# A change to a kernel

A Trainium2 kernel in Tile for eight cores. Each change is traced through the code before it is run; then its result is given, and at the end why.

## The inputs

From the reference program:

~~~python
kernel_name = 'mk_conv_preact_d1_conv_nchw128_cfd58e'
_drawn_inputs = setup_float32
def setup_float32(seed: int = 0):
    np.random.seed(seed)
    _w = jnp.asarray
    def _rec_inputs():
        import jax
        import jax.numpy as jnp
        _gk = jax.random.key(0)
        x = -0.0003929 + 0.9999 * jax.random.normal(jax.random.fold_in(_gk, 1), (2, 128, 256, 256), jnp.float32)
        return x
    x = _rec_inputs()
    def _L0_conv_setup():
        import jax, jax.numpy as jnp
        import numpy as np
        BS = 4
        NH = 8
        DH = 32
        DIN = 128
        DOUT = 128
        H = 256
        W = 256
        B = 2
        key = jax.random.key(0)
        k1, k2, k3 = jax.random.split(key, 3)
        x = jax.random.normal(k1, (B, DIN, H, W), jnp.float32)
        w_in = jax.random.normal(k2, (3 * NH * DH, DIN), jnp.float32) * 0.05
        b_in = jnp.full((3 * NH * DH,), 0.01, jnp.float32)
        w_out = jax.random.normal(k3, (DOUT, NH * DH), jnp.float32) * 0.05
        b_out = jnp.full((DOUT,), 0.01, jnp.float32)
        d = jnp.abs(jnp.arange(4 * BS, dtype=jnp.float32) - 2 * BS) ** 2.0
        vals = 1.0 / 16.0 * (d[:, None] + d[None, :]).reshape(-1)
        pce = jnp.tile(vals[None, :], (NH, 1)).astype(jnp.float32)
        return {'x': x, 'w_in': w_in, 'b_in': b_in, 'w_out': w_out, 'b_out': b_out, 'pce': pce}
    _L0_conv_all = _L0_conv_setup()
    _L0_conv_in = {k: v for k, v in _L0_conv_all.items() if k in ('w_in', 'b_in', 'w_out', 'b_out', 'pce', )}
    del _L0_conv_all
    return {
        "x": x,
        "L0_conv_w_in": _L0_conv_in["w_in"],
        "L0_conv_b_in": _L0_conv_in["b_in"],
        "L0_conv_w_out": _L0_conv_in["w_out"],
        "L0_conv_b_out": _L0_conv_in["b_out"],
        "L0_conv_pce": _L0_conv_in["pce"],
    }
def setup_float32(seed=0):
    import zlib
    import numpy as np
    out = dict(_drawn_inputs(seed))
    spreads = {'L0_conv_b_in': (0.009999999776482582, 0.2), 'L0_conv_b_out': (0.009999999776482582, 0.2)}
    factors = {}
    for name, (base, spread) in spreads.items():
        noise = np.random.default_rng([zlib.crc32(name.encode()), seed]).standard_normal(out[name].shape)
        drawn = base * np.exp(spread * noise) if base else spread * noise
        out[name] = jnp.asarray(drawn.astype(out[name].dtype))
    for name, factor in factors.items():
        out[name] = (out[name] * factor).astype(out[name].dtype)
    return out
def setup_inputs():
    return {k: jnp.asarray(v).astype(jnp.bfloat16) for k, v in setup_float32(0).items()}
~~~

## The kernel

This version passes the check below.

~~~python
import numpy as np
import ml_dtypes
import concourse.bass as bass
from concourse import mybir
from concourse.replica_groups import get_cc_xor_peer_info
BF = mybir.dt.bfloat16
F32 = mybir.dt.float32
ACT = mybir.ActivationFunctionType
ALU = mybir.AluOpType
AX = mybir.AxisListType
NBF = ml_dtypes.bfloat16
POOL = mybir.EngineType.Pool
def input_shard_spec():
    return {}
def tables():
    ident = np.eye(128, dtype=np.float32)
    ones = np.zeros((128, 32), np.float32)
    for p in range(128):
        ones[p, p // 16] = 1.0
    sel = np.zeros((128, 2, 128), np.float32)
    for s in range(4):
        for a in range(8):
            sel[32 * s + a, a // 4, 32 * (a % 4):32 * (a % 4) + 32] = 1.0
    grp = np.zeros((128, 128), np.float32)
    for p in range(128):
        grp[p, 4 * (p // 4):4 * (p // 4) + 4] = 1.0
    valid = np.full((1, 264, 264), -1e30, np.float32)
    valid[:, 4:260, 4:260] = 0.0
    core = np.zeros((8, 128, 16), np.float32)
    for r in range(8):
        core[r, :, 8] = float(r != 0)
        core[r, :, 9] = float(r != 7)
    return ident, ones, sel, grp, core, valid
def slow_path(tc, ins, out, xpad, vmap, cbf, grp_d):
    nc = tc.nc
    x, w_in, b_in = ins["x"], ins["L0_conv_w_in"], ins["L0_conv_b_in"]
    w_out, b_out, pce = ins["L0_conv_w_out"], ins["L0_conv_b_out"], ins["L0_conv_pce"]
    QS = 1.0 / float(np.sqrt(32.0))
    with (
        tc.sbuf_pool(name="slowsb", bufs=1) as cp,
        tc.psum_pool(name="slowps", bufs=1) as pp,
    ):
        wraw = cp.tile([128, 6, 128], BF, name="s_wraw")
        nc.sync.dma_start(out=wraw[:], in_=w_in[:, :].rearrange("(n p) c -> p n c", p=128))
        woraw = cp.tile([128, 256], BF, name="s_woraw")
        nc.sync.dma_start(out=woraw[:], in_=w_out[:, :])
        cb = cp.tile([128, 416], BF, name="s_cb")
        nc.sync.dma_start(out=cb[:], in_=cbf[:, :])
        ident = cb[:, 0:128]
        grp = cp.tile([128, 128], F32, name="s_grp")
        nc.sync.dma_start(out=grp[:], in_=grp_d[0, :, 16:144])
        bb = cp.tile([128, 8], BF, name="s_bb")
        nc.sync.dma_start(out=bb[:, 0:6].unsqueeze(2), in_=b_in[:].rearrange("(n p o) -> p n o", p=128, o=1))
        nc.sync.dma_start(out=bb[:, 6:7], in_=b_out[:].rearrange("(p o) -> p o", o=1))
        raw = cp.tile([128, 192], BF, name="s_raw")
        nc.vector.memset(raw[:], 0.0)
        for qr in range(4):
            for qc in range(4):
                p0 = 4 * qr + qc
                src = bass.AP(pce.tensor if hasattr(pce, "tensor") else pce, 68 - 16 * qc - qr, [[256, 8], [1, 188]])
                nc.sync.dma_start(out=raw[p0:128:16, 0:188], in_=src)
        nb = cp.tile([128, 12, 12], F32, name="s_nb")
        nc.vector.tensor_scalar(
            nb[:], raw[:].rearrange("p (c r) -> p r c", r=16)[:, 0:12, :], -1.0, None, op0=ALU.mult
        )
        zt = cp.tile([128, 1056], BF, name="s_zt")
        nc.vector.memset(zt[:], 0.0)
        onerow = cp.tile([128, 128], BF, name="s_one")
        nc.vector.memset(onerow[:], 1.0)
        qbd = cp.tile([128, 2, 128], BF, name="s_qbd")
        nc.vector.memset(qbd[:], 0.0)
        wT = cp.tile([128, 8, 128], BF, name="s_wT")
        for i in range(8):
            tp = pp.tile([128, 128], BF, tag="s_a", name=f"s_tp{i}")
            nc.tensor.transpose(tp[:], wraw[:, i, :] if i < 6 else woraw[:, 128 * (i - 6):128 * (i - 5)], ident)
            nc.vector.tensor_copy(wT[:, i, :], tp[:])
        for b in range(2):
            xp = xpad[b]
            nc.sync.dma_start(out=xp[:, 4:260, 4:260], in_=x[b, :, :, :])
            for r in (0, 260):
                nc.sync.dma_start(out=xp[:, r:r + 4, :], in_=zt[:].rearrange("p (a b) -> p a b", a=4))
                nc.sync.dma_start(out=xp[:, 4:260, r:r + 4], in_=zt[:, 0:1024].rearrange("p (a b) -> p a b", b=4))
            bst = cp.tile([128, 128, 6], F32, tag="s_bst", name=f"s_bst{b}")
            for q in range(8):
                xc = cp.tile([128, 32, 256], BF, tag="s_xc", name=f"s_xc{b}_{q}")
                nc.sync.dma_start(out=xc[:], in_=x[b, :, 32 * q:32 * q + 32, :])
                for k in range(16):
                    nc.vector.bn_stats(bst[:, 16 * q + k, :], xc[:, 2 * k:2 * k + 2, :].rearrange("p a b -> p (a b)"))
            mv = cp.tile([128, 2], F32, tag="s_mv", name=f"s_mv{b}")
            nc.vector.bn_aggr(mv[:], bst[:].rearrange("p a b -> p (a b)"))
            sq = cp.tile([128, 1], F32, tag="s_sq", name=f"s_sq{b}")
            nc.vector.tensor_tensor(sq[:], mv[:, 0:1], mv[:, 0:1], op=ALU.mult)
            nc.vector.tensor_tensor(mv[:, 1:2], mv[:, 1:2], sq[:], op=ALU.add)
            gp = pp.tile([128, 2], F32, tag="s_a", name=f"s_gp{b}")
            nc.tensor.matmul(gp[:], grp[:], mv[:], start=True, stop=True)
            gm = cp.tile([128, 2], F32, tag="s_gm", name=f"s_gm{b}")
            nc.vector.tensor_scalar(gm[:], gp[:], 0.25, None, op0=ALU.mult)
            nc.vector.tensor_tensor(sq[:], gm[:, 0:1], gm[:, 0:1], op=ALU.mult)
            nc.vector.tensor_tensor(gm[:, 1:2], gm[:, 1:2], sq[:], op=ALU.subtract)
            nc.vector.tensor_scalar(gm[:, 1:2], gm[:, 1:2], 0.0, 1e-5, op0=ALU.max, op1=ALU.add)
            rs = cp.tile([128, 1], F32, tag="s_rs", name=f"s_rs{b}")
            nc.scalar.activation(rs[:], gm[:, 1:2], ACT.Ln)
            nc.scalar.activation(rs[:], rs[:], ACT.Exp, scale=-0.5)
            mh = cp.tile([128, 2], BF, tag="s_mh", name=f"s_mh{b}")
            nc.vector.tensor_copy(mh[:, 0:1], gm[:, 0:1])
            nc.vector.tensor_tensor(mh[:, 1:2], gm[:, 0:1], mh[:, 0:1], op=ALU.subtract)
            wS = cp.tile([128, 6, 128], BF, tag="s_wS", name=f"s_wS{b}")
            nc.vector.tensor_scalar(wS[:, 0:2, :], wT[:, 0:2, :], rs[:], QS, op0=ALU.mult, op1=ALU.mult)
            nc.vector.tensor_scalar(wS[:, 2:6, :], wT[:, 2:6, :], rs[:], None, op0=ALU.mult)
            bqv = cp.tile([128, 4], F32, tag="s_bqv", name=f"s_bqv{b}")
            for i, (wi, sc) in enumerate([(0, QS), (1, QS), (4, 1.0), (5, 1.0)]):
                nc.vector.tensor_scalar(bqv[:, i:i + 1], bb[:, wi:wi + 1], sc, None, op0=ALU.mult)
                bp = pp.tile([128, 2], F32, tag="s_a", name=f"s_bp{b}{i}")
                nc.tensor.matmul(bp[:], wS[:, wi, :], mh[:], start=True, stop=True)
                for k in range(2):
                    nc.vector.tensor_tensor(bqv[:, i:i + 1], bqv[:, i:i + 1], bp[:, k:k + 1], op=ALU.subtract)
            bvb = cp.tile([128, 2], BF, tag="s_bvb", name=f"s_bvb{b}")
            nc.vector.tensor_copy(bvb[:], bqv[:, 2:4])
            yb = pp.tile([128, 1], F32, tag="s_a", name=f"s_yb{b}")
            for hg in range(2):
                nc.tensor.matmul(yb[:], wT[:, 6 + hg, :], bvb[:, hg:hg + 1], start=hg == 0, stop=hg == 1)
            bo = cp.tile([128, 1], F32, tag="s_bo", name=f"s_bo{b}")
            nc.vector.tensor_tensor(bo[:], yb[:], bb[:, 6:7], op=ALU.add)
            with tc.For_i(0, 256, 4) as i:
                with tc.For_i(0, 256, 4) as j:
                    xw = cp.tile([128, 12, 12], BF, tag="s_xw", name=f"s_xw{b}")
                    nc.sync.dma_start(out=xw[:], in_=xp[:, bass.ds(i, 12), bass.ds(j, 12)])
                    vm = cp.tile([128, 12, 12], BF, tag="s_vm", name=f"s_vm{b}")
                    nc.sync.dma_start(out=vm[0:1], in_=vmap[0:1, bass.ds(i, 12), bass.ds(j, 12)])
                    xf = xw[:].rearrange("p a b -> p (a b)")
                    xq = xw[:, 4:8, 4:8]
                    kp = pp.tile([128, 2, 144], F32, tag="s_k", name=f"s_kp{b}")
                    qp = pp.tile([128, 2, 16], F32, tag="s_a", name=f"s_qp{b}")
                    for hg in range(2):
                        nc.tensor.matmul(kp[:, hg], wS[:, 2 + hg, :], xf, start=True, stop=True)
                        nc.tensor.matmul(qp[:, hg].rearrange("p (a b) -> p a b", a=4), wS[:, hg, :], xq, start=True, stop=True)
                    kw = cp.tile([128, 2, 144], BF, tag="s_kw", name=f"s_kw{b}")
                    nc.vector.tensor_copy(kw[:], kp[:])
                    for h in range(8):
                        hg, a = divmod(h, 4)
                        pr = slice(32 * a, 32 * a + 32)
                        nc.vector.tensor_scalar(
                            qbd[pr, hg, 16 * h:16 * h + 16], qp[pr, hg, :], bqv[pr, hg:hg + 1], None, op0=ALU.add
                        )
                    sc = pp.tile([128, 144], F32, tag="s_s", name=f"s_sc{b}")
                    nc.tensor.matmul(sc[:], qbd[:, 0, :], kw[:, 0, :], start=True, stop=False)
                    nc.tensor.matmul(sc[:], qbd[:, 1, :], kw[:, 1, :], start=False, stop=False)
                    nc.tensor.matmul(
                        sc[:], onerow[0:1, :], vm[0:1].rearrange("p a b -> p (a b)"), start=False, stop=True
                    )
                    s = cp.tile([128, 144], F32, tag="s_sb", name=f"s_sb{b}")
                    nc.vector.tensor_tensor(s[:], sc[:], nb[:].rearrange("p a b -> p (a b)"), op=ALU.add)
                    mx = cp.tile([128, 2], F32, tag="s_mx", name=f"s_mx{b}")
                    nc.vector.tensor_reduce(mx[:, 0:1], s[:], axis=AX.X, op=ALU.max)
                    nc.vector.tensor_scalar(s[:], s[:], mx[:, 0:1], None, op0=ALU.subtract)
                    p_ = cp.tile([128, 144], F32, tag="s_p", name=f"s_p{b}")
                    nc.scalar.activation(p_[:], s[:], ACT.Exp, accum_out=mx[:, 1:2])
                    nc.vector.reciprocal(mx[:, 1:2], mx[:, 1:2])
                    pb = cp.tile([128, 144], BF, tag="s_pb", name=f"s_pb{b}")
                    nc.vector.tensor_scalar(pb[:], p_[:], mx[:, 1:2], None, op0=ALU.mult)
                    t1 = pp.tile([128, 2, 128], BF, tag="s_t", name=f"s_t{b}")
                    nc.tensor.transpose(t1[:, 0, :], pb[:, 0:128], ident)
                    nc.tensor.transpose(t1[0:16, 1, :], pb[:, 128:144], ident)
                    pT = cp.tile([128, 2, 128], BF, tag="s_pT", name=f"s_pT{b}")
                    nc.vector.tensor_copy(pT[:, 0, :], t1[:, 0, :])
                    nc.vector.tensor_copy(pT[0:16, 1, :], t1[0:16, 1, :])
                    vp = pp.tile([128, 2, 256], F32, tag="s_v", name=f"s_vp{b}")
                    wv = wS[:, 4:6, :].rearrange("p a b -> p (a b)")
                    nc.tensor.matmul(vp[:, 0, :], xf[:, 0:128], wv, start=True, stop=True)
                    nc.tensor.matmul(vp[0:16, 1, :], xf[:, 128:144], wv, start=True, stop=True)
                    vw = cp.tile([128, 2, 256], BF, tag="s_vw", name=f"s_vw{b}")
                    nc.scalar.activation(vw[:, 0, :], vp[:, 0, :], ACT.Copy)
                    nc.scalar.activation(vw[0:16, 1, :], vp[0:16, 1, :], ACT.Copy)
                    op = pp.tile([128, 2, 64], F32, tag="s_o", name=f"s_o{b}")
                    for hg in range(2):
                        f = slice(128 * hg, 128 * hg + 128)
                        c = slice(64 * hg, 64 * hg + 64)
                        nc.tensor.matmul(op[:, hg], vw[:, 0, f], pT[:, 0, c], start=True, stop=False)
                        nc.tensor.matmul(op[:, hg], vw[0:16, 1, f], pT[0:16, 1, c], start=False, stop=True)
                    on = cp.tile([128, 2, 16], BF, tag="s_on", name=f"s_on{b}")
                    for a in range(4):
                        pr = slice(32 * a, 32 * a + 32)
                        nc.vector.tensor_copy(on[pr, :, :], op[pr, :, 16 * a:16 * a + 16])
                    y = pp.tile([128, 4, 4], F32, tag="s_y", name=f"s_y{b}")
                    for hg in range(2):
                        nc.tensor.matmul(
                            y[:].rearrange("p a b -> p (a b)"), wT[:, 6 + hg, :], on[:, hg, :], start=hg == 0, stop=hg == 1
                        )
                    yo = cp.tile([128, 4, 4], BF, tag="s_yo", name=f"s_yo{b}")
                    nc.vector.scalar_tensor_tensor(yo[:], y[:], bo[:], xq, op0=ALU.add, op1=ALU.add)
                    nc.sync.dma_start(out=out[b, :, bass.ds(i, 4), bass.ds(j, 4)], in_=yo[:])
def kernel(tc, ins, outs):
    nc = tc.nc
    x, out = ins["x"], outs[0]
    w_in, b_in = ins["L0_conv_w_in"], ins["L0_conv_b_in"]
    w_out, b_out, pce = ins["L0_conv_w_out"], ins["L0_conv_b_out"], ins["L0_conv_pce"]
    ident_np, ones_np, sel_np, grp_np, core_np, valid_np = tables()
    cbf = nc.inline_tensor(np.concatenate([ident_np, ones_np, sel_np.reshape(128, 256)], 1).astype(NBF), name="cbf")
    core_d = nc.inline_tensor(np.concatenate([core_np, np.broadcast_to(grp_np, (8, 128, 128))], 2), name="core_tab")
    vmap = nc.inline_tensor(valid_np.astype(NBF), name="vmap")
    xpad = [nc.dram_tensor(f"xpad{b}", [128, 264, 264], BF) for b in range(2)]
    land = [nc.dram_tensor(f"landing{i}", [128, 256, 256], BF) for i in range(2)]
    QS = 1.0 / float(np.sqrt(32.0))
    turn = [0]
    def bank():
        turn[0] += 1
        return f"m{turn[0] % 3}"
    keep = tc.sbuf_pool(name="keep", bufs=1)
    verdict = keep.__enter__().tile([1, 1], mybir.dt.int32, name="verdict")
    with (
        tc.sbuf_pool(name="const", bufs=1) as cp,
        tc.sbuf_pool(name="work", bufs=2) as wp,
        tc.psum_pool(name="ps", bufs=1) as pp,
        tc.tile_pool(name="vd", bufs=3, space=bass.MemoryType.DRAM) as dp,
    ):
        nc.scalar.preload_act_table_set("natural_log_exp_and_others")
        SP, PE, AC, DV = (mybir.EngineType.SP, mybir.EngineType.PE, mybir.EngineType.Activation, mybir.EngineType.DVE)
        order = tc.manual_schedule(engines={PE, AC, DV, POOL, SP})
        order.__enter__()
        wraw = cp.tile([128, 6, 128], BF, name="wraw")
        nc.scalar.dma_start(out=wraw[:], in_=w_in[:, :].rearrange("(n p) c -> p n c", p=128))
        woraw = cp.tile([128, 256], BF, name="woraw")
        nc.scalar.dma_start(out=woraw[:], in_=w_out[:, :])
        cb = cp.tile([128, 416], BF, name="cb")
        nc.scalar.dma_start(out=cb[:], in_=cbf[:, :])
        ident, ones, sel = cb[:, 0:128], cb[:, 128:160], cb[:, 160:416].rearrange("p (g d) -> p g d", g=2)
        bb = cp.tile([128, 8], BF, name="bb")
        nc.gpsimd.dma_start(out=bb[:, 0:6].unsqueeze(2), in_=b_in[:].rearrange("(n p o) -> p n o", p=128, o=1))
        nc.gpsimd.dma_start(out=bb[:, 6:7], in_=b_out[:].rearrange("(p o) -> p o", o=1))
        pt = cp.tile([128, 205], BF, name="pt")
        for wa in range(4):
            src = bass.AP(pce.tensor if hasattr(pce, "tensor") else pce, 16 * wa, [[256, 8], [1, 4], [1, 205]])
            nc.gpsimd.dma_start(out=pt[wa:128:4, :], in_=src)
        pid = nc.sync.partition_id()
        xb = [cp.tile([128, 256, 40], BF, name=f"xb{b}") for b in range(2)]
        xv = [t[:, :, :] for t in xb]
        xrow = x.rearrange("b c h w -> b c (h w)")
        def xload(b, row, n):
            nc.sync.dma_start(
                out=xv[b][:, row:row + n, :],
                in_=xrow[b, :, bass.ds(32 * pid + (256 * row - 4), 256 * n)].rearrange("c (h w) -> c h w", w=256)[:, :, 0:40],
            )
        def xload_ends(b):
            for c, n, src in ((4, 32, 32 * pid), (0, 4, 4 * ((63 * pid) // 8)), (36, 4, 4 * (63 - (63 * (7 - pid)) // 8))):
                nc.sync.dma_start(out=xv[b][:, 0:256:255, c:c + n], in_=x[b, :, 0:256:255, bass.ds(src, n)])
        NKB, NVB = 3, 4
        kbd = [cp.tile([128, 2, 40, 4, 16], BF, name=f"kbd{i}") for i in range(NKB)]
        vbd = [cp.tile([128, 40, 128], BF, name=f"vbd{i}") for i in range(NVB)]
        SH = [(0, 2560), (2560, 2560), (5120, 2048), (7168, 1024)]
        spare = [kbd[2][:].rearrange("p g j h k -> p (g j h k)"), vbd[3][:].rearrange("p a b -> p (a b)")]
        share = [spare[q // 2][:, (SH[q][0] % 5120):(SH[q][0] % 5120) + SH[q][1]] for q in range(4)]
        for q in range(4):
            nc.sync.dma_start(out=share[q], in_=xrow[0, :, bass.ds(8192 * pid + SH[q][0], SH[q][1])])
        xload(0, 1, 31)
        xload(0, 32, 32)
        xload_ends(0)
        coret = cp.tile([128, 144], F32, name="coret")
        nc.sync.dma_start(out=coret[:].unsqueeze(1), in_=core_d[bass.ds(pid, 1), :, :].rearrange("a p f -> p a f"))
        corec, grp = coret[:, 0:16], coret[:, 16:144]
        nc.vector.memset(kbd[0][:], 0.0)
        nc.vector.memset(kbd[1][:], 0.0)
        nc.gpsimd.memset(vbd[0][:], 0.0)
        nc.gpsimd.memset(vbd[1][:], 0.0)
        wT = cp.tile([128, 6, 128], BF, name="wT")
        woT = cp.tile([128, 2, 128], BF, name="woT")
        for i in range(8):
            tp = pp.tile([128, 128], BF, tag=bank(), name=f"tp{i}")
            src = wraw[:, i, :] if i < 6 else woraw[:, 128 * (i - 6):128 * (i - 5)]
            nc.tensor.transpose(tp[:], src, ident)
            nc.scalar.activation(wT[:, i, :] if i < 6 else woT[:, i - 6, :], tp[:], ACT.Copy)
        bst = cp.tile([128, 16, 6], F32, name="bst")
        def stat(b, k):
            nc.vector.bn_stats(bst[:, k, :], xv[b][:, 16 * k:16 * k + 16, 4:36])
        def moments(mine, n=16):
            nc.vector.bn_aggr(mine[:], bst[:, 0:n].rearrange("p a b -> p (a b)"))
            nc.vector.tensor_tensor(msq[:], mine[:, 0:1], mine[:, 0:1], op=ALU.mult)
            nc.vector.tensor_tensor(mine[:, 1:2], mine[:, 1:2], msq[:], op=ALU.add)
        asum = cp.tile([128, 2, 6], F32, name="asum")
        junk = wp.tile([128, 512], BF, tag="stg", name="junk")
        nd = na = 0
        for q in range(4):
            for k in range(SH[q][1] // 512):
                part = share[q][:, 512 * k:512 * k + 512]
                if k < (2, 2, 1, 1)[q]:
                    nc.scalar.activation(junk[:], part, ACT.Identity, accum_out=asum[:, 0, na:na + 1])
                    nc.scalar.activation(junk[:], part, ACT.Square, accum_out=asum[:, 1, na:na + 1])
                    na += 1
                else:
                    nc.vector.bn_stats(bst[:, nd, :], part)
                    nd += 1
        ept = cp.tile([128, 205], BF, name="ept")
        nc.scalar.activation(ept[:], pt[:], ACT.Exp, scale=-1.0)
        def warm(k):
            wt = pp.tile([128, 2, 512], F32, tag="s", name="warm")
            for _ in range(k):
                nc.tensor.matmul(wt[:, 0, :], wT[:, 0, :], kbd[0][:].rearrange("p g j h k -> p (g j h k)")[:, 0:512], start=True, stop=True)
        warm(36)
        mine = [cp.tile([128, 2], F32, name=f"mine{b}") for b in range(2)]
        every = [cp.tile([128, 8, 2], F32, name=f"every{b}") for b in range(2)]
        msq = cp.tile([128, 1], F32, name="msq")
        moments(mine[0], 10)
        adev = cp.tile([128, 2], F32, name="adev")
        nc.vector.tensor_reduce(adev[:], asum[:], axis=AX.X, op=ALU.add)
        nc.vector.tensor_scalar(adev[:], adev[:], 1.0 / 8192.0, None, op0=ALU.mult)
        nc.vector.scalar_tensor_tensor(mine[0][:], mine[0][:], 5120.0 / 8192.0, adev[:], op0=ALU.mult, op1=ALU.add)
        with tc.collective(replica_groups=[list(range(8))], shared_outs=[every[0][:]], sems=1) as cc:
            cc.remote_dma_broadcast_einops(every[0][:], mine[0][:], remote_sem=cc.sems[0], repeat="R p f -> S p R f")
            nc.gpsimd.memset(xv[0][:, 64, 0:1], 0.0)
            cc.wait_inc(cc.sems[0], 16, acquire=[every[0][:]])
        for row, n in ((64, 32), (96, 32), (128, 64), (192, 63)):
            xload(0, row, n)
        t2 = cp.tile([128, 3, 3, 4, 4], BF, name="t2")
        ev = ept[:]
        for u in range(3):
            src = bass.AP(ev.tensor, ev.offset + 76 - 4 * u, [list(ev.ap[0]), [64, 3], [-16, 4], [-1, 4]])
            nc.gpsimd.tensor_copy(t2[:, u], src)
        eb = cp.tile([128, 3, 3, 8, 16], BF, name="eb")
        CG = [1, 2, 0]
        for g in range(3):
            for dh in range(3):
                r0 = (CG[g] - dh) % 3
                n = len(range(r0, 8, 3))
                nc.gpsimd.tensor_copy(
                    eb[:, g, :, r0:8:3, :],
                    t2[:, :, dh].rearrange("p u a w -> p u (a w)").unsqueeze(2).to_broadcast([128, 3, n, 16]),
                )
        for k, row in enumerate((0, 7)):
            nc.gpsimd.tensor_scalar(eb[:, 2, :, row, :], eb[:, 2, :, row, :], corec[:, 8 + k:9 + k], None, op0=ALU.mult)
        nc.gpsimd.memset(kbd[2][:], 0.0)
        nc.gpsimd.memset(vbd[2][:], 0.0)
        wl = [(0, QS), (1, QS), (4, 1.0), (5, 1.0)]
        bqvs = [cp.tile([128, 4], F32, name=f"bqv{b}") for b in range(2)]
        wSs = [cp.tile([128, 6, 128], BF, name=f"wS{b}") for b in range(2)]
        mbs = [cp.tile([128, 2], BF, name=f"mb{b}") for b in range(2)]
        bos = [cp.tile([128, 1], F32, name=f"bo{b}") for b in range(2)]
        for b in range(2):
            for i, (wi, sc) in enumerate(wl):
                nc.vector.tensor_scalar(bqvs[b][:, i:i + 1], bb[:, wi:wi + 1], sc, None, op0=ALU.mult)
        st = cp.tile([128, 2], F32, name="st")
        mv = cp.tile([128, 2], F32, name="mv")
        var = cp.tile([128, 1], F32, name="var")
        sd = cp.tile([128, 1], F32, name="sd")
        rs = cp.tile([128, 1], F32, name="rs")
        bvb = cp.tile([128, 2], BF, name="bvb")
        def scale_stats(b):
            nc.vector.tensor_reduce(st[:], every[b][:].rearrange("p r f -> p f r"), axis=AX.X, op=ALU.add)
            gp = pp.tile([128, 2], F32, tag=bank(), name=f"gp{b}")
            nc.tensor.matmul(gp[:], grp, st[:], start=True, stop=True)
            nc.vector.tensor_scalar(mv[:], gp[:], 1.0 / 32.0, None, op0=ALU.mult)
            if b == 0:
                warm(8)
        def scale_weights(b):
            nc.vector.tensor_tensor(var[:], mv[:, 0:1], mv[:, 0:1], op=ALU.mult)
            nc.vector.tensor_tensor(var[:], mv[:, 1:2], var[:], op=ALU.subtract)
            nc.vector.tensor_scalar(var[:], var[:], 0.0, 1e-5, op0=ALU.max, op1=ALU.add)
            nc.vector.tensor_copy(mbs[b][:, 0:1], mv[:, 0:1])
            nc.vector.tensor_tensor(mbs[b][:, 1:2], mv[:, 0:1], mbs[b][:, 0:1], op=ALU.subtract)
            nc.scalar.activation(sd[:], var[:], ACT.Ln)
            nc.scalar.activation(rs[:], sd[:], ACT.Exp, scale=-0.5)
            nc.vector.tensor_scalar(wSs[b][:, 4:6, :], wT[:, 4:6, :], rs[:], None, op0=ALU.mult)
            nc.vector.tensor_scalar(wSs[b][:, 0:2, :], wT[:, 0:2, :], rs[:], QS, op0=ALU.mult, op1=ALU.mult)
            nc.vector.tensor_scalar(wSs[b][:, 2:4, :], wT[:, 2:4, :], rs[:], None, op0=ALU.mult)
        pgood = cp.tile([128, 2], F32, name="pgood")
        psq = cp.tile([128, 205], F32, name="psq")
        nc.vector.tensor_tensor(psq[:], pt[:], pt[:], op=ALU.mult)
        nc.vector.tensor_reduce(pgood[:, 1:2], psq[:], axis=AX.X, op=ALU.max)
        nc.vector.tensor_scalar(pgood[:, 0:1], pgood[:, 1:2], 400.0, None, op0=ALU.is_le)
        def biases(b, part):
            bqv = bqvs[b]
            for i in part:
                bp = pp.tile([128, 2], F32, tag=bank(), name=f"bp{b}{i}")
                nc.tensor.matmul(bp[:], wSs[b][:, wl[i][0], :], mbs[b][:], start=True, stop=True)
                for k in range(2):
                    nc.vector.tensor_tensor(bqv[:, i:i + 1], bqv[:, i:i + 1], bp[:, k:k + 1], op=ALU.subtract)
        def round_bias(b):
            nc.vector.tensor_copy(bvb[:], bqvs[b][:, 2:4])
        def out_bias(b):
            yb = pp.tile([128, 1], F32, tag=bank(), name=f"yb{b}")
            for hg in range(2):
                nc.tensor.matmul(yb[:], woT[:, hg, :], bvb[:, hg:hg + 1], start=hg == 0, stop=hg == 1)
            nc.vector.tensor_tensor(bos[b][:], yb[:], bb[:, 6:7], op=ALU.add)
        scale_stats(0)
        scale_weights(0)
        qr = cp.tile([128, 2, 16, 128], BF, name="qr")
        vd = [nc.dram_tensor(f"vd{b}", [64, 10, 16, 256], BF) for b in range(2)]
        wvs = [w[:, 4:6, :].rearrange("p a b -> p (a b)") for w in wSs]
        def mt(name):
            return pp.tile([128, 512], F32, tag=bank(), name=name)
        kns = {}
        def kpart(n, hg, a, eng=None, ceng=None):
            b, t = divmod(n, 16)
            if n not in kns:
                kns[n] = wp.tile([128, 2, 4, 160], BF, tag="kn", name=f"kn{n}")
            kn = kns[n]
            ps = mt(f"kp{n}_{hg}{a}")
            for jj in range(2):
                c0 = 16 * t + 8 * a + 4 * jj
                nc.tensor.matmul(
                    ps[:, 160 * jj:160 * jj + 160].rearrange("p (i h w) -> p h i w", w=4, h=4),
                    wSs[b][:, 2 + hg, :],
                    xv[b][:, c0:c0 + 4, :].rearrange("p h (i w) -> p h i w", w=4),
                    start=True, stop=True,
                )
            dst = kn[:, hg, 2 * a:2 * a + 2].rearrange("p j k -> p (j k)")
            if eng == "act":
                nc.scalar.activation(dst, ps[:, 0:320], ACT.Copy)
            else:
                nc.vector.tensor_copy(dst, ps[:, 0:320])
            if a == 1:
                kb = kbd[n % NKB]
                for h in range(4):
                    (ceng or nc.gpsimd).tensor_copy(
                        kb[32 * h:32 * h + 32, hg, :, h, :],
                        kn[32 * h:32 * h + 32, hg].rearrange("p j (i k) -> p (j i) k", k=16),
                    )
        def qproj(n):
            b, t = divmod(n, 16)
            s0 = 4 * (n % 4)
            for hg in range(2):
                ps = mt(f"qp{n}_{hg}")
                nc.tensor.matmul(
                    ps[:].rearrange("p (j w h) -> p j w h", j=4, h=4), wSs[b][:, hg, :],
                    xv[b][:, 16 * t:16 * t + 16, 4:36].rearrange("p (j h) w -> p j w h", h=4),
                    start=True, stop=True,
                )
                nc.scalar.activation(qr[:, hg, s0:s0 + 4, :].rearrange("p j k -> p (j k)"), ps[:], ACT.Identity, bias=bqvs[b][:, hg:hg + 1])
        vns = {}
        def vpart(b, i, half, a, eng="dve"):
            if a == 0:
                vns[(b, i, half)] = wp.tile([128, 4, 256], BF, tag="vn", bufs=3, name=f"vn{b}_{i}_{half}")
            vn = vns[(b, i, half)]
            ps = mt(f"vp{b}_{i}_{half}{a}")
            for k in range(2):
                nc.tensor.matmul(
                    ps[:, 256 * k:256 * k + 256],
                    xv[b][:, 128 * half:128 * half + 128, 4 * i + 2 * a + k],
                    wvs[b], start=True, stop=True,
                )
            dst = vn[:, 2 * a:2 * a + 2].rearrange("p a b -> p (a b)")
            if eng == "act":
                nc.scalar.activation(dst, ps[:], ACT.Copy)
            else:
                nc.vector.tensor_copy(dst, ps[:])
            if a == 1:
                vwrite(b, i, half, vn[:])
        def vwrite(b, i, half, vn):
            nc.sync.dma_start(
                out=vd[b][32 * half:32 * half + 32, i, :, :].rearrange("j (h w) f -> j h (w f)", w=4),
                in_=vn.rearrange("p w f -> p (w f)"),
            )
        vst = {}
        def vramp(i):
            if i < 5:
                vn = wp.tile([128, 4, 256], BF, tag="p", bufs=10, name=f"vn{i}_r")[:]
            elif i < 9:
                if i % 2:
                    vst[i // 2] = wp.tile([128, 2, 4, 256], BF, tag="stg", name=f"vst{i}")
                vn = vst[(i - 1) // 2 if i % 2 == 0 else i // 2][:, (i - 1) % 2]
            else:
                vn = wp.tile([128, 4, 256], BF, tag="vn", bufs=3, name=f"vn{i}_r")[:]
            dst = vn.rearrange("p a b -> p (a b)")
            def mms(out, ks):
                for z, k in enumerate(ks):
                    nc.tensor.matmul(out[:, 256 * z:256 * z + 256], xv[0][:, 0:128, 4 * i + k], wvs[0], start=True, stop=True)
            for z in range(2):
                ps = mt(f"vr{i}_{z}")
                mms(ps, (2 * z, 2 * z + 1))
                if z:
                    nc.scalar.activation(dst[:, 512:1024], ps[:], ACT.Copy)
                else:
                    nc.vector.tensor_copy(dst[:, 512 * z:512 * z + 512], ps[:])
            vwrite(0, i, 0, vn)
        def vload(n, two=False):
            b, t = divmod(n, 16)
            vb = vbd[n % NVB]
            for a in range(8):
                (nc.scalar if two and a % 2 else nc.sync).dma_start(
                    out=vb[16 * a:16 * a + 16, :, 32 * (a % 4):32 * (a % 4) + 32],
                    in_=vd[b][4 * t:4 * t + 4, :, :, 32 * a:32 * a + 32].rearrange("j i k f -> k (j i) f"),
                )
        GS0 = 22
        pu = {}
        gs = {}
        pend = []
        late = []
        def flush_mult():
            while pend:
                pend.pop(0)()
        def score_col(b, j):
            psa = pp.tile([128, 2, 512], F32, tag="s", name=f"sc{b}_{j}")
            psb = pp.tile([128, 512], F32, tag="sb", name=f"sd{b}_{j}")
            pt_ = wp.tile([128, 3, 3, 128], BF, tag="p", bufs=10, name=f"p{b}_{j}")
            n = 16 * b + j // 4
            u0, u1 = (1 if j == 0 else 0), (2 if j == 63 else 3)
            cols = []
            lo, hi = j - 1 + u0, j - 1 + u1
            while lo < hi:
                e = min(hi, (lo // 16 + 1) * 16)
                cols.append((lo, e))
                lo = e
            for g in range(3):
                for i in range(CG[g], 10, 3):
                    r0, r1 = max(0, i - 2), min(7, i) + 1
                    for lo, e in cols:
                        ua = lo - (j - 1)
                        for hg in range(2):
                            nc.tensor.matmul(
                                (psa[:, g] if g < 2 else psb[:])[64 * hg:64 * hg + 64, 0:384].rearrange("p (u k) -> p u k", u=3)[:, ua:ua + e - lo, 16 * r0:16 * r1],
                                kbd[n % NKB][:, hg, (j % 4) * 10 + i, :, :].rearrange("p h k -> p (h k)"),
                                qr[:, hg, lo % 16:lo % 16 + e - lo, 16 * r0:16 * r1],
                                start=True, stop=True,
                            )
            pv = pt_[:, :, u0:u1, :].rearrange("p s u k -> p s (u k)")
            ev_ = eb[:, :, u0:u1].rearrange("p s u r k -> p s (u r k)")
            nc.scalar.activation(pv[:, 0:2], psa[:, :, 128 * u0:128 * u1], ACT.Exp)
            nc.scalar.activation(pv[:, 2], psb[:, 128 * u0:128 * u1], ACT.Exp)
            flush_mult()
            pend.append(lambda: nc.vector.tensor_tensor(pv, pv, ev_, op=ALU.mult))
            pu[(b, j)] = pt_
            if b == 1 and 4 * (GS0 - 16) - 1 <= j <= 4 * 14 + 3:
                gt = wp.tile([128, 3, 128], BF, tag="gs", bufs=8, name=f"gs{b}_{j}")
                gs[(b, j)] = gt
                def add():
                    nc.vector.tensor_tensor(gt[:, u0:u1], pt_[:, 0, u0:u1], pt_[:, 1, u0:u1], op=ALU.add)
                    nc.vector.tensor_tensor(gt[:, u0:u1], gt[:, u0:u1], pt_[:, 2, u0:u1], op=ALU.add)
                pend.append(lambda: late.append(add))
        def pslot(b, j, g):
            return pu[(b, j)], g
        ssb = {}
        Rs = {}
        def sums(n):
            flush_mult()
            b, t = divmod(n, 16)
            ss = mt(f"ss{n}")
            A = [[(2, g), (5, g)] for g in range(3)]
            B = [[(3, g), (0, g)] for g in range(3)]
            C = [[(1, g), (4, g)] for g in range(3)]
            base = (A if t < 15 else B) + [C[0]]
            rest = (B if t < 15 else A) + C[1:]
            lists = [list(z) for z in base]
            for k, z in enumerate(rest):
                lists[k % 4] += z
            lists = [[(jj, g) for jj, g in z if 0 <= 4 * t - 1 + jj < 64] for z in lists]
            rows = 128
            if GS0 <= n < 31:
                lists = [[(2, -1), (5, 0)], [(3, -1), (0, -1), (5, 1)], [(1, -1), (4, -1), (5, 2)], []]
                rows = 96
            for k in range(max(map(len, lists))):
                for s in range(4):
                    if k >= len(lists[s]):
                        continue
                    jj, g = lists[s][k]
                    j = 4 * t - 1 + jj
                    c0, c1 = max(4 * t, j - 1), min(4 * t + 3, j + 1) + 1
                    u0 = c0 - (j - 1)
                    src = gs[(b, j)][:] if g < 0 else pu[(b, j)][:, g]
                    nc.tensor.matmul(
                        ss[32 * s:32 * s + 32, 128 * (c0 - 4 * t):128 * (c1 - 4 * t)],
                        ones,
                        src[:, u0:u0 + c1 - c0, :].rearrange("p u k -> p (u k)"),
                        start=k == 0, stop=k == len(lists[s]) - 1, skip_group_check=True,
                    )
            ssb[n] = wp.tile([128, 512], BF, tag="ssb", name=f"ssb{n}")
            nc.scalar.activation(ssb[n][0:rows], ss[0:rows], ACT.Copy, accum_out=acc[0:rows, 0, n:n + 1])
        Ls = {}
        def sumb(n):
            rows = 96 if GS0 <= n < 31 else 128
            Ls[n] = wp.tile([128, 2, 512], F32, tag="L", bufs=1, name=f"L{n}")
            for hg in range(2):
                sp = mt(f"sp{n}_{hg}")
                nc.tensor.matmul(sp[:], sel[0:rows, hg, :], ssb[n][0:rows], start=True, stop=True)
                nc.scalar.activation(Ls[n][:, hg], sp[:], ACT.Ln)
        def recip(n):
            Rs[n] = wp.tile([128, 2, 512], BF, tag="R", bufs=2, name=f"R{n}")
            nc.scalar.activation(Rs[n][:], Ls[n][:], ACT.Exp, scale=-1.0, accum_out=acc[:, 1, n:n + 1])
        Os = {}
        Ons = {}
        def avpart(n, jj):
            b, t = divmod(n, 16)
            j = 4 * t - 1 + jj
            if not 0 <= j < 64:
                return
            first, last = (0 if t else 1), (5 if t < 15 else 4)
            if jj == first:
                Os[n] = pp.tile([128, 2, 512], F32, tag="O", bufs=1, name=f"O{n}")
            Ov = Os[n][:].rearrange("p g (j k) -> p g j k", j=4)
            for i in range(10):
                g = CG.index(i % 3)
                c0, c1 = max(4 * t, j - 1), min(4 * t + 3, j + 1) + 1
                r0, r1 = max(0, i - 2), min(7, i) + 1
                p_, sl = pslot(b, j, g)
                u0 = c0 - (j - 1)
                vb = vbd[(16 * b + j // 4) % NVB]
                for hg in range(2):
                    nc.tensor.matmul(
                        Ov[:, hg, c0 - 4 * t:c1 - 4 * t, 16 * r0:16 * r1],
                        vb[64 * hg:64 * hg + 64, (j % 4) * 10 + i, :],
                        p_[64 * hg:64 * hg + 64, sl, u0:u0 + c1 - c0, 16 * r0:16 * r1],
                        start=jj == first and i == 0, stop=jj == last and i == 9, skip_group_check=True,
                    )
            if jj == last:
                flush_mult()
            for z in ((0, 1) if n == 31 else (2,)) if jj == last else ():
                f = slice(0, 512) if z == 2 else slice(256 * z, 256 * z + 256)
                if z != 1:
                    Ons[n] = wp.tile([128, 2, 512], BF, tag="On", name=f"On{n}")
                nc.vector.tensor_tensor(Ons[n][:, :, f], Os[n][:, :, f], Rs[n][:, :, f], op=ALU.mult)
        stg = {}
        sizes = [4, 4, 2, 2, 2, 2, 2, 2] + [1] * 11 + [0.5] * 2
        first_of = [sum(sizes[:k]) for k in range(len(sizes))]
        def piece(n):
            gi = max(k for k in range(len(sizes)) if first_of[k] <= n)
            return gi, int(n - first_of[gi]), sizes[gi]
        def place(gi):
            row, rn = int(16 * first_of[gi]), int(16 * sizes[gi])
            return row // 256, row % 256, rn
        copied = [0]
        def ready(n):
            gi, _, w = piece(copied[0])
            return copied[0] < 32 and first_of[gi] + w <= n - 1
        def copy_next():
            gi, q, w = piece(copied[0])
            copy(gi, q, q + min(w, 1))
            copied[0] += min(w, 1)
        def yout(n):
            t = int(n)
            b, t = divmod(t, 16)
            r0, rn = (0, 16) if n < 31 else (int(16 * (n - 31)), 8)
            y = mt(f"y{n}")
            for hg in range(2):
                nc.tensor.matmul(
                    y[:, 0:32 * rn].rearrange("p (j h w) -> p j h w", j=rn // 4, h=4), woT[:, hg, :],
                    Ons[int(n)][:, hg, 32 * r0:32 * (r0 + rn)].rearrange("p (j w h) -> p j h w", j=rn // 4, h=4),
                    start=hg == 0, stop=hg == 1,
                )
            gi, q, w = piece(n)
            if q == 0:
                stg[gi] = wp.tile([128, int(16 * w), 32], BF, tag="stg" if w > 1 else "stgs", bufs=2 if w > 1 else 5, name=f"stg{gi}")
            nc.vector.scalar_tensor_tensor(
                stg[gi][:, 16 * q:16 * q + rn, :], y[:, 0:32 * rn].rearrange("p (h w) -> p h w", w=32), bos[b][:],
                xv[b][:, 16 * t + r0:16 * t + r0 + rn, 4:36], op0=ALU.add, op1=ALU.add,
            )
        def peer(arm):
            return get_cc_xor_peer_info(arm.logical, arm.logical % 8, node_id_4=arm.node_id_4)
        acc = cp.tile([128, 2, 32], F32, name="acc")
        flags = cp.tile([128, 8], F32, name="flags")
        myflag = cp.tile([128, 1], F32, name="myflag")
        nc.gpsimd.memset(flags[:], 1.0)
        nc.gpsimd.memset(acc[:], 0.0)
        with tc.collective(
            replica_groups=[list(range(8))],
            shared_outs=[l[:, :, :] for l in land] + [every[1][:], flags[:]], sems=len(sizes) + 2,
        ) as cc:
            def fan_in(arm):
                return sum(
                    bin(get_cc_xor_peer_info(arm.logical + k, k, node_id_4=arm.node_id_4).peer_dma_mask).count("1")
                    for k in range(1, 8)
                )
            def send(gi):
                b, h, n = place(gi)
                for arm in tc.SwitchCoreId([POOL, SP], n=128):
                    r = arm.logical % 8
                    if r == 0:
                        nc.sync.dma_start(out=land[b][:, h:h + n, 0:32], in_=stg[gi][:])
                        cc.wait_inc(cc.sems[gi], fan_in(arm), acquire=[land[b][:, h:h + n, 32:256]])
                    else:
                        pi = peer(arm)
                        cc.remote_dma(
                            land[b][:, h:h + n, 32 * r:32 * r + 32], stg[gi][:], remote_sem=cc.sems[gi],
                            pid=pi.peer_pid, routing_id=pi.peer_routing_id, dma_engine_mask=pi.peer_dma_mask,
                        )
            def copy(gi, k0, k1):
                b, h, n = place(gi)
                for arm in tc.SwitchCoreId([SP], n=128):
                    if arm.logical % 8 == 0:
                        nc.sync.dma_start(
                            out=out[b, :, h + int(16 * k0):h + int(16 * k1), :], in_=land[b][:, h + int(16 * k0):h + int(16 * k1), :]
                        )
            def send_flag():
                good = cp.tile([128, 2, 32], F32, name="good")
                nc.vector.tensor_scalar(good[:], acc[:], 1e12, None, op0=ALU.is_lt)
                nc.vector.tensor_reduce(myflag[:], good[:].rearrange("p a b -> p (a b)"), axis=AX.X, op=ALU.min)
                for arm in tc.SwitchCoreId([POOL], n=128):
                    r = arm.logical % 8
                    if r == 0:
                        nc.gpsimd.tensor_copy(flags[:, 0:1], myflag[:])
                        cc.wait_inc(cc.sems[-1], fan_in(arm), acquire=[flags[:]])
                    else:
                        pi = peer(arm)
                        cc.remote_dma(
                            flags[:, r:r + 1], myflag[:], remote_sem=cc.sems[-1],
                            pid=pi.peer_pid, routing_id=pi.peer_routing_id, dma_engine_mask=pi.peer_dma_mask,
                        )
            def units(n):
                if n > 31:
                    return []
                b, t = divmod(n, 16)
                return [(b, j) for j in range(0 if t == 0 else 4 * t + 1, min(4 * t + 4, 63) + 1)]
            if True:
                todo = [(0, i, 1) for i in range(10)] + [(1, i, h) for h in range(2) for i in range(10)]
                def kq(n, ceng):
                    qproj(n)
                    for hg in range(2):
                        for a in range(2):
                            kpart(n, hg, a, "act" if a else "dve", ceng)
                biases(0, (0, 1))
                kq(0, nc.vector)
                for i in range(3):
                    vramp(i)
                score_col(0, 0)
                kq(1, nc.gpsimd)
                for i in range(3, 6):
                    vramp(i)
                score_col(0, 1)
                for i in range(6, 8):
                    vramp(i)
                score_col(0, 2)
                for i in range(8, 10):
                    vramp(i)
                for k in range(3):
                    vload(k)
                score_col(0, 3)
                score_col(0, 4)
                kq(2, nc.gpsimd)
                nc.gpsimd.memset(vbd[3][:], 0.0)
                for n in range(32):
                    us = units(n + 1)
                    if n == 0:
                        for row, k in ((1, 63), (64, 64)):
                            xload(1, row, k)
                        xload_ends(1)
                    if n == 1:
                        for row, k in ((128, 64), (192, 63)):
                            xload(1, row, k)
                    c = {2: (0, 3), 3: (3, 7), 4: (7, 9), 5: (9, 12), 6: (12, 16)}.get(n)
                    bns = list(range(*c)) if c else []
                    if n == 7:
                        moments(mine[1])
                        cc.remote_dma_broadcast_einops(every[1][:], mine[1][:], remote_sem=cc.sems[-2], repeat="R p f -> S p R f")
                        cc.wait_inc(cc.sems[-2], 16, acquire=[every[1][:]])
                    nv = (2, 2, 1, 1, 2, 2, 0, 0, 2, 2, 2, 2, 1, 1, 1, 1, 1, 1, 1, 1, 2, 2)[n] if n < 22 else 0
                    vs = [todo.pop(0) for _ in range(min(nv, len(todo)))]
                    pk = n + 3 < 32
                    K = [(lambda hg=hg, a=a: kpart(n + 3, hg, a)) if pk else None for hg in range(2) for a in range(2)]
                    V = [(lambda v=v, a=a: vpart(*v, a, "act" if a and n < 6 else "dve")) for v in vs for a in range(2)]
                    V += [None] * (4 - len(V))
                    A = [(lambda jj=jj: avpart(n, jj)) if n >= 0 else None for jj in range(6)]
                    on = n >= 0
                    extra = {}
                    if n == 0:
                        extra = {1: [lambda: biases(0, (2, 3))], 2: [lambda: round_bias(0)]}
                    if n == 1:
                        extra = {1: [lambda: out_bias(0)]}
                    if n == 7:
                        extra = {2: [lambda: scale_stats(1)], 3: [lambda: scale_weights(1)]}
                    if 8 <= n <= 11:
                        extra = {1: [lambda: biases(1, (n - 8,))]}
                    if n == 14:
                        extra = {0: [lambda: round_bias(1)], 1: [lambda: out_bias(1)]}
                    Q = [lambda: qproj(n + 3)] if pk else []
                    AV = [[a] if a else [] for a in A]
                    KP = [[k] if k else [] for k in K]
                    VP = [[v] if v else [] for v in V]
                    SM = [lambda: sums(n)]
                    SB = [lambda: sumb(n)]
                    YO = [lambda: yout(n - 1)] if n >= 1 else []
                    RC = [lambda: recip(n)]
                    H0 = [lambda: (yout(31), send(len(sizes) - 2))] if n == 31 else []
                    periods = [
                        KP[0] + KP[1] + SM,
                        VP[2] + VP[3] + AV[0] + AV[1] + AV[2],
                        KP[2] + YO + SB + RC,
                        KP[3] + VP[0] + VP[1] + AV[3] + Q + AV[4] + AV[5],
                    ]
                    ky = 2 if n < 31 else 0
                    if n in (29, 30):
                        periods = [
                            KP[0] + KP[1] + SM,
                            SB + AV[0] + AV[1] + AV[2] + RC,
                            YO,
                            KP[3] + VP[0] + VP[1] + AV[3] + AV[4] + AV[5] + Q,
                        ]
                    if n == 31:
                        periods = [SM + AV[0] + YO, SB + RC, AV[1] + AV[2] + AV[3] + AV[4], H0]
                    if len(us) == 5:
                        score_col(*us.pop(0))
                    for k, fills in enumerate(periods):
                        if k < len(us):
                            score_col(*us[k])
                        for f in fills + extra.get(k, []):
                            f()
                        if k >= 2:
                            for add in late[:2]:
                                add()
                            del late[:2]
                        if bns:
                            stat(1, bns.pop(0))
                        if k == 0 and n == 30:
                            copy_next()
                        if k == ky:
                            if n >= 1:
                                gi, q, w = piece(n - 1)
                                if q == w - 1:
                                    send(gi)
                            for _ in range(2 if n in (16, 22, 23) else 1):
                                if n != 30 and ready(n):
                                    copy_next()
                    if n >= 0 and n + 3 < 32:
                        vload(n + 3)
                yout(31.5)
                send(len(sizes) - 1)
                while copied[0] < 32:
                    copy_next()
                send_flag()
        mv4 = cp.tile([128, 4], F32, name="mv4")
        nc.vector.tensor_reduce(mv4[:, 0:1], flags[:], axis=AX.X, op=ALU.min)
        nc.vector.tensor_tensor(mv4[:, 0:1], mv4[:, 0:1], pgood[:, 0:1], op=ALU.min)
        nc.vector.memset(mv4[:, 1:2], 1.0)
        cnt = pp.tile([1, 1], F32, tag=bank(), name="cnt")
        nc.tensor.matmul(cnt[:], mv4[:, 0:1], mv4[:, 1:2], start=True, stop=True)
        nc.vector.tensor_copy(verdict[:], cnt[:])
        order.__exit__(None, None, None)
    ok = nc.values_load(verdict[0:1, 0:1], min_val=0, max_val=128)
    with tc.If(ok < 128):
        slow_path(tc, ins, out, xpad, vmap, cbf, core_d)
    keep.__exit__(None, None, None)
~~~

## The check

Each version is built for the chip and then run in the instruction-level simulator with its race detector on. The run must end, and the outputs must be finite and agree with the reference within bounds. A version can fail by a data race, a semaphore race, a deadlock, NaN or inf, wrong values, a read of memory that it has not written, or a refusal by the build. The simulator fills memory that was never written with NaN and refuses most reads of bytes that still belong to an earlier tile. Tile gives a tile its slot at its first write; tiles of one tag take their slots in the order in which the code first writes them, while other ready work may be reordered; a deadlock over slots is found when the kernel is built. The race detector takes semaphore waits and drains, with what follows from them, as order. Queue order serves between TensorE's matmuls and transposes, except in the row-tile case below; on another engine it does not order a compute instruction's write after an earlier compute instruction's read, whatever the distance. It also counts as data races, when nothing orders them, two engines on one PSUM bank and 32-partition quadrant, reads included; two matmuls from different row tiles of one tiling mode into one bank and quadrant; and two Pool instructions in which different Q7 cores both read or both write the same 16 partitions, the cores being counted from each operand's start partition. A wait on an engine's compute instruction covers its earlier compute instructions. Most reads of SBUF or PSUM bytes last written under another tensor's name are refused, padding included.

## Change 1, to the kernel above

~~~diff
--- before.py
+++ after.py
@@ -524,6 +524,9 @@
                     nc.vector.tensor_tensor(gt[:, u0:u1], pt_[:, 0, u0:u1], pt_[:, 1, u0:u1], op=ALU.add)
                     nc.vector.tensor_tensor(gt[:, u0:u1], gt[:, u0:u1], pt_[:, 2, u0:u1], op=ALU.add)
                 pend.append(lambda: late.append(add))
+        def gadds():
+            while late:
+                late.pop(0)()
         def pslot(b, j, g):
             return pu[(b, j)], g
         ssb = {}
@@ -543,7 +546,7 @@
             lists = [[(jj, g) for jj, g in z if 0 <= 4 * t - 1 + jj < 64] for z in lists]
             rows = 128
             if GS0 <= n < 31:
-                lists = [[(2, -1), (5, 0)], [(3, -1), (0, -1), (5, 1)], [(1, -1), (4, -1), (5, 2)], []]
+                lists = [[(2, -1), (5, 0)], [(3, -1), (0, -1), (5, 1)], [(1, -1), (5, 2), (4, -1)], []]
                 rows = 96
             for k in range(max(map(len, lists))):
                 for s in range(4):
@@ -770,7 +773,7 @@
                         KP[0] + KP[1] + SM,
                         VP[2] + VP[3] + AV[0] + AV[1] + AV[2],
                         KP[2] + YO + SB + RC,
-                        KP[3] + VP[0] + VP[1] + AV[3] + Q + AV[4] + AV[5],
+                        KP[3] + VP[0] + VP[1] + AV[3] + [gadds] + Q + AV[4] + AV[5],
                     ]
                     ky = 2 if n < 31 else 0
                     if n in (29, 30):
@@ -789,10 +792,8 @@
                             score_col(*us[k])
                         for f in fills + extra.get(k, []):
                             f()
-                        if k >= 2:
-                            for add in late[:2]:
-                                add()
-                            del late[:2]
+                        if k == 2:
+                            gadds()
                         if bns:
                             stat(1, bns.pop(0))
                         if k == 0 and n == 30:
~~~

### Trace

1. The diff, hunk by hunk.
 - Hunk 1 adds `gadds()`, which pops and runs everything in the Python list `late`. Each entry is an `add` closure writing one `gs` tile (SBUF, tag "gs", `bufs=8`) with two DVE adds that read a `p` tile.
 - Hunk 2 reorders the third list in `sums` for `GS0 <= n < 31`: `(1,-1),(5,2),(4,-1)`. It touches partitions 64-95 of the `ss` bank.
 - Hunk 3 puts `[gadds]` after `AV[3]` in period 3 of the default `periods`.
 - Hunk 4 replaces the drain of `late[:2]` at the end of every `k >= 2` by `gadds()` at the end of `k == 2` only.

2. Hunk 1. `late` is bound before `gadds` is defined, and `gadds` only mutates it, so the name resolves. In `add`, the names `gt`, `pt_`, `u0`, `u1` belong to one call of `score_col`, so no late-binding slip exists. The operands are bf16 SBUF tiles on VectorE as before. This closes by Python scoping.

3. Hunk 2: does the new order damage accumulation in the quadrant of s=2? Take n=22, t=6.
 - k=0: (1,-1) is j=24, c0=24, c1=26, so columns 0:256 with `start`.
 - k=1: (5,2) is j=28, c0=27, c1=28, so columns 384:512 without start.
 - k=2: (4,-1) is j=27, c0=26, c1=28, so columns 256:512 with stop.
 
 The Trainium skill's PSUM page states that a first matmul clears the written-bits of the whole 2 KiB bank on the quadrants it writes, and that a later matmul overwrites where the bit is clear and adds where it is set. Columns 384:512 are overwritten at k=1. At k=2 columns 256:384 are overwritten and 384:512 are added. The same terms are summed, in another order. The other lists sit in other quadrants, and the longest list still has length 3. No fault here.

4. How an add gets into `late`. `score_col` ends with `pend.append(mult)` and, for b=1 and 23 <= j <= 59, `pend.append(lambda: late.append(add))`. The add therefore enters `late` only at a later `flush_mult()`, which runs in the next `score_col`, at the head of `sums`, and in `avpart` when `jj == last`.

5. First trips. At n=20 (t=4) `units(21)` gives j=21..24.
 - k=2 scores 23. At k=3, `score_col(1,24)` flushes 23 into `late`, and after `AV[3]` the new `gadds` writes gs(23).
 - `AV[5]` is the last jj and flushes 24 into `late`. Nothing drains it in this period.
 
 At n=21, j=25..28:
 - `sums(21)` flushes 25, and `score_col(1,27)` flushes 26. The `k == 2` drain writes 24, 25, 26.
 - k=3 flushes 27, and period 3's `gadds` writes it. `AV[5]` leaves 28 in `late`.
 
 At n=22 `sums(22)` reads gs for jj=0..4, that is j=23..27. All are written. jj=5 (j=28) reads `pu`, not `gs`. This trip closes.

6. A middle trip, n=25 (t=9), j=41..44: carried over is 40. The k=2 drain writes 40, 41, 42; period 3 writes 43; 44 carries over. `sums(26)` reads j=39..43, all written. The column that carries over is always jj=5 of the next `sums`, read from `pu`, so the default shape works.

7. Is the ring of 8 `gs` slots at risk from the later adds? gs(j) reuses the slot of j-8. gs(56) is written at n=29, k=2, and needs gs(48) free. Column 48 is last read as `gs` in `sums(28)` (t=12, jj=1), earlier in program order. The `p` tiles live until the `avpart` of a later row block anyway; column 4t+8 is still jj=1 of n+2, after its add at n+1. No cycle follows from this.

8. Last trips: n in (29, 30) replaces `periods`. Its fourth entry is `KP[3] + VP[0] + VP[1] + AV[3] + AV[4] + AV[5] + Q`, with no `gadds`. Does something still drain there? At n=29 (t=13) `units(30)` gives j=57..60. Carried over from n=28 (t=12, j=53..56) is 56.
 - k=0: `score_col(1,57)`, then `sums(29)` flushes 57. `late` = 56, 57. `sums(29)` reads j=51..55, all written by n=28.
 - k=1: scores 58; `AV[0..2]` include no last jj.
 - k=2: `score_col(1,59)` flushes 58. The fill is `yout(28)`, which flushes nothing. The drain writes 56, 57, 58; the entry of 59 is still in `pend`.
 - k=3: `score_col(1,60)` flushes 59. `late` = [add 59]. No `gadds` is among the fills, and the end-of-period drain no longer covers k=3. j=60 has no `gs`, since 4*14+3 = 59.
 
 So n=29 ends with gs(1,59) unwritten. The old code drained it at the end of k=3.

9. Who reads gs(1,59)? At n=30, t=14, k=0: `score_col(1,61)`, then `sums(30)`. As 22 <= 30 < 31, the third list has (4,-1), j = 56-1+4 = 59, and `src = gs[(b, j)][:]` feeds a matmul with columns c0=58, c1=60, u0=0, so `src[:, 0:2, :]`. The Python key exists since `gt` was allocated in `score_col`, so no KeyError arises. The first drain after it is the `k == 2` one of n=30. The matmul is thus traced before the only instructions writing that tile; the dependency then recorded is write-after-read, the wrong way round, and no ordering can supply the data.

10. What lies in those bytes: counting from j=23, column 59 is the 37th `gs` tile, ring position 36 mod 8 = 4, previously held by j=51. At the read the tile has had no write, so the memory is either without a slot or still holds another tile's data. A slot wait at build, with a DVE write queued behind the PE read, is a less direct alternative.

11. Forecast, ranked. The reorder in `sums` and the default schedule hold. The read of gs(1,59) in `sums(30)` before its add is fixed by trace order and happens on every schedule and every core. The expected first failure is a refused read of an unwritten tile holding stale bytes; a build-time deadlock over the tile's slot is second.

Verdict before the run: it reads memory that it has not written, or goes out of bounds (chance of passing: 3 in 100).

### Result

The version read memory that it had not written, or went out of bounds.

~~~text
concourse.bass_interp.WorkerFailure: Worker process crashed during simulation: 2 (exit code 1), 3 (exit code 1), 4 (exit code 1), 5 (exit code 1), 6 (exit code 1), 7 (exit code 1), 8 (exit code 1)
Worker 2 raised RuntimeError: Attempt to read data for sbuf tensor gs1_59_12922 (id: 421) accessed memory that's potentially conflicting with
- gs1_53_12322 (line 521, id: 400)
(The other workers' errors are in this exception's `raised`, and on stderr.)
~~~

## Why change 1 failed

Another version passed the same check. Against the failing version:

~~~diff
--- before.py
+++ after.py
@@ -517,7 +517,7 @@
             flush_mult()
             pend.append(lambda: nc.vector.tensor_tensor(pv, pv, ev_, op=ALU.mult))
             pu[(b, j)] = pt_
-            if b == 1 and 4 * (GS0 - 16) - 1 <= j <= 4 * 14 + 3:
+            if b == 1 and 4 * (GS0 - 16) - 1 <= j <= 4 * 13 + 3:
                 gt = wp.tile([128, 3, 128], BF, tag="gs", bufs=8, name=f"gs{b}_{j}")
                 gs[(b, j)] = gt
                 def add():
@@ -545,7 +545,7 @@
                 lists[k % 4] += z
             lists = [[(jj, g) for jj, g in z if 0 <= 4 * t - 1 + jj < 64] for z in lists]
             rows = 128
-            if GS0 <= n < 31:
+            if GS0 <= n < 30:
                 lists = [[(2, -1), (5, 0)], [(3, -1), (0, -1), (5, 1)], [(1, -1), (5, 2), (4, -1)], []]
                 rows = 96
             for k in range(max(map(len, lists))):
@@ -567,7 +567,7 @@
             nc.scalar.activation(ssb[n][0:rows], ss[0:rows], ACT.Copy, accum_out=acc[0:rows, 0, n:n + 1])
         Ls = {}
         def sumb(n):
-            rows = 96 if GS0 <= n < 31 else 128
+            rows = 96 if GS0 <= n < 30 else 128
             Ls[n] = wp.tile([128, 2, 512], F32, tag="L", bufs=1, name=f"L{n}")
             for hg in range(2):
                 sp = mt(f"sp{n}_{hg}")
~~~

The new code drains `late` in two places: `if k == 2: gadds()`, and the `[gadds]` fill in the default period 3. The `if n in (29, 30)` branch replaces `periods` and has no such fill. At n=29, `score_col(1,60)` in period 3 flushes the add of column 59 into `late`, and nothing runs it. At n=30, `sums(30)` reads that tile through `(4, -1)`, since 4*14-1+4 = 59. The next drain comes only at k=2 of n=30, so the read is traced before any write. The message says the bytes conflict with `gs1_53`.

In the passing kernel, `if k >= 2:` with `late[:2]` also drained after period 3 and so wrote 59 at n=29.

The repair is a cure. Hunk 1 stops `gs` tiles at j=55, and hunk 2 makes `sums(30)` read the `p` tiles. Hunk 3 returns `sumb` to 128 rows to match. Column 55 is added in period 3 of n=28.

The deciding rule, that a read must follow its tile's write, comes from the message and the stated check. The refusal is the simulator's; no chip was run. By the code, the matmul would put another tile's partial sums into columns 256:512 on partitions 64-95, giving wrong softmax denominators.

The trace in hindsight. The forecast was right; steps 8 and 9 decided it: n=29 ends with column 59 unwritten, and `sums(30)` reads it.

Step 10 is false: "previously held by j=51". The message names `gs1_53`. Step 7 shares the error: "gs(j) reuses the slot of j-8". Slots likely return in order of last read. `sums(29)` last reads 53, then 54, 52 and 51, and 55 stays live. Three older slots are free and go to 56, 57 and 58, so 59 gets the slot of 53.

The result settles the doubt between a refused read and a deadlock over the slot: the program was built, then refused in simulation.

To carry over. When a deferred write is drained at fewer points, check each branch that replaces the schedule list holding the new drain. For its last trip, confirm that every queued write runs before the next reader.
